# A change to a kernel

A Trainium2 kernel in Tile for eight cores. Each change is traced through the code before it is run; then its result is given, and at the end why.

## The inputs

From the reference program:

~~~python
kernel_name = 'mk_cond_resid_d2_seqx_r4_b4075b'
~~~

The reference program's inputs, by name, type and shape, before any split over the cores:

~~~text
x: bfloat16 [64, 64, 256]
cond_1024: bfloat16 [64, 256]
L0_cond_weight: bfloat16 [512, 512]
L0_cond_bias: bfloat16 [512]
L1_cond_gate_w: bfloat16 [768, 4]
L1_cond_gate_b: bfloat16 [4]
L1_cond_time_w: bfloat16 [256, 8]
L1_cond_time_b: bfloat16 [8]
L1_cond_ew1: bfloat16 [4, 256, 1024]
L1_cond_eb1: bfloat16 [4, 1024]
L1_cond_ew2: bfloat16 [4, 1024, 256]
L1_cond_eb2: bfloat16 [4, 256]
L1_cond_sw1: bfloat16 [256, 1024]
L1_cond_sb1: bfloat16 [1024]
L1_cond_sw2: bfloat16 [1024, 256]
L1_cond_sb2: bfloat16 [256]
~~~

## The kernel

This version passes the check below.

~~~python
import numpy as np
from contextlib import ExitStack
import concourse.bass as bass
from concourse import mybir
from concourse.libnrt import PhysicalAddress
from concourse.replica_groups import get_dma_mask_from_physical, logical_to_physical_core_id
BF = mybir.dt.bfloat16
F32 = mybir.dt.float32
ALU = mybir.AluOpType
ACT = mybir.ActivationFunctionType
ENG = mybir.EngineType
AX = mybir.AxisListType
TB = 8
T = 64
U = 256
E = 4
HEAD = 21
GROUPS = [(0, 8), (8, 21), (21, 32), (32, 42), (42, 50), (50, 57), (57, 64)]
WINDOW = 610.0
MM = 27.0
BLOCKS = [(0, 16), (16, 32), (32, 48), (48, 64)]
def live(g):
    t0, t1 = GROUPS[g]
    drop = (2,) if t1 <= HEAD else (1,) if t0 >= HEAD and t1 <= 2 * HEAD else ()
    return [e for e in (0, 1, 3, 2) if e not in drop]
def input_shard_spec():
    ax = ("core_a", "core_b", "hbm")
    return {"x": (ax, None, None), "cond_1024": (ax, None)}
def kernel(tc, ins, outs):
    nc = tc.nc
    out = outs[0]
    ng = len(GROUPS)
    with ExitStack() as es:
        cp = es.enter_context(tc.sbuf_pool(name="const", bufs=1))
        wk = es.enter_context(tc.sbuf_pool(name="work", bufs=2))
        x = ins["x"]
        xtok = cp.tile([128, 4, U], BF, name="xtok")
        w0 = cp.tile([128, 4, 512], BF, name="w0")
        w0d = ins["L0_cond_weight"][:, :].rearrange("(k p) n -> p k n", p=128)
        h0 = cp.tile([TB, U], BF, name="h0")
        brow = cp.tile([128, 512], BF, name="brow")
        rows = cp.tile([128, 128], BF, name="rows")
        def load_x(g, eng):
            eng.dma_start(out=xtok[:, g, :], in_=x[:, 16 * g:16 * g + 16, :].rearrange("b t u -> t b u"))
        nc.sync.dma_start(out=w0[:, 2:4, :], in_=w0d[:, 2:4, :])
        nc.scalar.dma_start(out=w0[:, 0:2, :], in_=w0d[:, 0:2, :])
        load_x(0, nc.sync)
        nc.scalar.dma_start(out=h0[:], in_=ins["cond_1024"][:, :])
        nc.vector.memset(brow[:], 0.0)
        nc.vector.memset(brow[0:1, 0:256], 1.0)
        nc.scalar.dma_start(out=brow[1:2, :], in_=ins["L0_cond_bias"][None, :])
        nc.scalar.preload_act_table_set("gelu_apprx_tanh_and_others")
        ident = cp.tile([128, 128], BF, name="ident")
        warm = cp.tile([128, 512], BF, name="warm")
        nc.gpsimd.memset(warm[:], 0.0)
        nc.gpsimd.memset(ident[:], 1.0)
        nc.gpsimd.affine_select(out=ident[:], in_=ident[:], compare_op=ALU.is_equal, fill=0.0, base=0,
                                pattern=[[-1, 128]], channel_multiplier=1)
        ones = cp.tile([128, 128], BF, name="ones")
        nc.gpsimd.memset(ones[:], 1.0)
        D0 = [[cp.tile([128, 8, 4], F32, name=f"d0_{q}{i}") for i in range(2)] for q in range(2)]
        for q in range(2):
            for i in range(2):
                nc.gpsimd.memset(D0[q][i][:, :, 0], 0.0)
                nc.gpsimd.memset(D0[q][i][:, :, 1], -1.0)
                nc.gpsimd.memset(D0[q][i][:, :, 3], 1.0)
        for g in range(1, 4):
            load_x(g, nc.sync)
        nc.vector.memset(rows[:], 0.0)
        nc.sync.dma_start(out=rows[0:32, :], in_=ins["L1_cond_eb1"][:, :].rearrange("e (c p) -> (e c) p", p=128))
        nc.sync.dma_start(out=rows[32:40, :], in_=ins["L1_cond_sb1"][:].rearrange("(c p) -> c p", p=128))
        nc.sync.dma_start(out=rows[40:48, :], in_=ins["L1_cond_eb2"][:, :].rearrange("e (c p) -> (e c) p", p=128))
        nc.sync.dma_start(out=rows[48:50, :], in_=ins["L1_cond_sb2"][:].rearrange("(c p) -> c p", p=128))
        w1 = [cp.tile([128, 2, 1024], BF, name=f"w1_{e}") for e in range(5)]
        w2 = [cp.tile([128, 8, U], BF, name=f"w2_{e}") for e in range(5)]
        for e in (4, 0, 1, 3, 2):
            a, b = (ins["L1_cond_sw1"][:, :], ins["L1_cond_sw2"][:, :]) if e == 4 else (ins["L1_cond_ew1"][e, :, :], ins["L1_cond_ew2"][e, :, :])
            nc.sync.dma_start(out=w1[e][:], in_=a.rearrange("(k p) n -> p k n", p=128))
            nc.sync.dma_start(out=w2[e][:], in_=b.rearrange("(k p) n -> p k n", p=128))
        rx = [cp.tile([64, 16, U], BF, name=f"rx{b}") for b in range(4)]
        for b in range(4):
            nc.sync.dma_start(out=rx[b][:], in_=warm[0:64, None, 0:U].to_broadcast([64, 16, U]))
        gw = cp.tile([128, 6, E], BF, name="gw")
        nc.gpsimd.dma_start(out=gw[:], in_=ins["L1_cond_gate_w"][:, :].rearrange("(a p) e -> p a e", p=128))
        tw = cp.tile([128, 2, 8], BF, name="tw")
        nc.gpsimd.dma_start(out=tw[:], in_=ins["L1_cond_time_w"][:, :].rearrange("(k p) e -> p k e", p=128))
        gb = cp.tile([TB, 12], BF, name="gb")
        nc.gpsimd.dma_start(out=gb[:, 0:4], in_=ins["L1_cond_gate_b"][None, :].broadcast_to([TB, 4]))
        nc.gpsimd.dma_start(out=gb[:, 4:12], in_=ins["L1_cond_time_b"][None, :].broadcast_to([TB, 8]))
        GT = cp.tile([128, 4, 2, E], BF, name="GT")
        gs = cp.tile([128, 6, E], F32, name="gs")
        nc.gpsimd.tensor_scalar(out=gs[:, 0:2, :], in0=gw[:, 0:2, :], scalar1=1.0 / 64, scalar2=None, op0=ALU.mult)
        nc.gpsimd.tensor_scalar(out=gs[:, 2:6, :], in0=gw[:, 2:6, :], scalar1=1.0 / 43, scalar2=None, op0=ALU.mult)
        nc.gpsimd.tensor_tensor(out=GT[:, 0], in0=gs[:, 0:2, :], in1=gs[:, 2:4, :], op=ALU.add)
        nc.gpsimd.tensor_tensor(out=GT[:, 1], in0=gs[:, 0:2, :], in1=gs[:, 4:6, :], op=ALU.add)
        nc.gpsimd.tensor_tensor(out=gs[:, 0:2, :], in0=gs[:, 0:2, :], in1=gs[:, 2:4, :], op=ALU.add)
        nc.gpsimd.tensor_tensor(out=GT[:, 2], in0=gs[:, 0:2, :], in1=gs[:, 4:6, :], op=ALU.add)
        nc.gpsimd.tensor_scalar(out=GT[:, 3], in0=GT[:, 2], scalar1=0.5, scalar2=None, op0=ALU.mult)
        xT = cp.tile([128, 2, T * TB], BF, name="xT")
        hT0 = cp.tile([128, 2, TB], BF, name="hT0")
        H0 = cp.tile([128, 2, TB], BF, name="H0")
        rowsT = cp.tile([128, 50], F32, name="rowsT")
        D1 = [cp.tile([128, 16, 4], F32, name=f"d1_{i}") for i in range(2)]
        hist = cp.tile([128, T, 16, 4], BF, name="hist")
        x1T = cp.tile([128, 2, T * TB], BF, name="x1T")
        base = cp.tile([128, 2, T * TB], BF, name="base")
        ysb = [cp.tile([128, 2, T * TB], BF, name=f"y{e}") for e in range(E)]
        prod = [cp.tile([128, 2, T * TB], BF, name=f"pr{e}") for e in range(E)]
        mine = [cp.tile([128, U], BF, name=f"mine{b}") for b in range(4)]
        S = cp.tile([128, 5, 16], BF, name="S")
        nc.gpsimd.memset(prod[2][:, :, 0:HEAD * TB], 0.0)
        nc.gpsimd.memset(prod[1][:, :, HEAD * TB:2 * HEAD * TB], 0.0)
        pR = es.enter_context(tc.psum_pool(name="pR", bufs=1))
        ps = es.enter_context(tc.psum_pool(name="ps", bufs=2))
        R = [[pR.tile([128, T, TB], F32, name=f"R{j}{q}") for q in range(2)] for j in range(2)]
        act_q, dve_q, pe_q = [], [], []
        clock = [0]
        held = {"l1": 0, "l2": 0, "hb": 0}
        def xpose(g, cut):
            p = ps.tile([128, 2, 128], BF, name="l2")
            held["l2"] += 1
            for k in range(2):
                nc.tensor.transpose(p[:, k, :], xtok[:, g, k * 128:(k + 1) * 128], ident[:])
            def copy(c0, c1):
                nc.vector.tensor_copy(xT[:, :, g * 128 + c0:g * 128 + c1], p[:, :, c0:c1])
                if c1 == 128:
                    held["l2"] -= 1
                    have[g] = clock[0]
            for c0, c1 in zip((0,) + cut, cut + (128,)):
                dve_q.append((200.0, lambda c0=c0, c1=c1: copy(c0, c1)))
        def pre(j, q, t0, t1, first):
            o = R[j][q][:, t0:t1, :]
            col = slice(j * 256 + q * 128, j * 256 + q * 128 + 128)
            res = []
            for i, (lhsT, rhs) in enumerate(((w0[:, 0, col], xT[:, 0, t0 * TB:t1 * TB]), (w0[:, 1, col], xT[:, 1, t0 * TB:t1 * TB]),
                                             (brow[:, col], ones[:, 0:(t1 - t0) * TB]))):
                res.append(((t1 - t0) * TB / 2.4 + 3, lambda: have.get(t0 // 16, 99) < clock[0],
                            lambda i=i, lhsT=lhsT, rhs=rhs: nc.tensor.matmul(o, lhsT=lhsT, rhs=rhs, start=first and i == 0, stop=False, skip_group_check=True)))
            return res
        have = {}
        always = lambda: True
        free = lambda slot: lambda: held[slot] < 2
        wp = ps.tile([128, 512], F32, name="l1")
        def keep_warm(n):
            for _ in range(n):
                nc.tensor.matmul(wp[:], lhsT=warm[:, 0:128], rhs=warm[:], start=True, stop=True)
        with tc.manual_schedule(engines={ENG.PE, ENG.DVE}):
            keep_warm(8)
            nc.vector.tensor_scalar(out=w0[:, 2:4, :], in0=w0[:, 2:4, :], scalar1=0.5, scalar2=None, op0=ALU.mult)
            xpose(0, (32,))
            p = ps.tile([128, 2, TB], BF, name="l2")
            for k in range(2):
                nc.tensor.transpose(p[:, k, :], h0[:, k * 128:(k + 1) * 128], ident[0:TB, 0:TB])
            dve_q.pop(0)[1]()
            nc.vector.tensor_scalar(out=H0[:], in0=p[:], scalar1=2.0, scalar2=None, op0=ALU.mult)
            nc.vector.tensor_copy(D1[0][:, :, 1:3], p[:].rearrange("p k b -> p (k b)")[:, :, None].to_broadcast([128, 16, 2]))
            dve_q.append((80.0, lambda: nc.vector.tensor_copy(hT0[:], p[:])))
            hflat = hT0[:].rearrange("p k b -> p (k b)")
            for q in range(2):
                for j in range(2):
                    for _, _, go in pre(j, q, 0, 4, True):
                        go()
        def ffn(g):
            t0, t1 = GROUPS[g]
            s = slice(t0 * TB, t1 * TB)
            n = (t1 - t0) * TB
            cpb = 4
            mm = n / 2.4 + 5.0
            blocks = [b for b, (u0, u1) in enumerate(BLOCKS) if u0 < t1 and t0 < u1]
            hs, p1, p2, done = {}, {}, {}, {}
            on_dve = lambda c: c < cpb and t1 < T
            def bias(e, c):
                def go():
                    if c % cpb and on_dve(c):
                        return
                    if c % cpb == 0:
                        held["l1"] += 1
                        p1[e] = ps.tile([128, cpb, n], F32, name="l1")
                    if c == 0:
                        hs[e] = wk.tile([128, 8, 104], BF, name="hs", bufs=4)
                        done[e] = []
                    if on_dve(c):
                        return
                    r0 = e * 8 + c
                    nc.tensor.matmul(p1[e][:, c % cpb:c % cpb + 2, :], lhsT=rows[:], rhs=ident[:, r0:r0 + 2, None].to_broadcast([128, 2, n]),
                                     start=(c % cpb == 0), stop=False, skip_group_check=True)
                return (0.0 if on_dve(c) else n / 1.2 + 4.0, free("l1") if c % cpb == 0 else always, go)
            def l1(e, c, k):
                def go():
                    nc.tensor.matmul(p1[e][:, c % cpb, :], lhsT=w1[e][:, k, c * 128:c * 128 + 128], rhs=x1T[:, k, s],
                                     start=(on_dve(c) and c % cpb == 0 and k == 0), stop=(k == 1), skip_group_check=True)
                    if c % cpb == cpb - 1 and k == 1:
                        pt = p1[e]
                        o = hs[e][:, c + 1 - cpb:c + 1, 0:n]
                        def gelu(src, slot):
                            held[slot] -= 1
                            nc.scalar.activation(out=o, in_=src, func=ACT.Gelu_apprx_tanh)
                            done[e].append(clock[0])
                        def add():
                            r0 = e * 8 + c + 1 - cpb
                            hb = wk.tile([128, cpb, 104], F32, name="hb", bufs=3)
                            held["l1"] -= 1
                            held["hb"] += 1
                            nc.vector.tensor_tensor(out=hb[:, :, 0:n], in0=pt[:], in1=rowsT[:, r0:r0 + cpb, None].to_broadcast([128, cpb, n]), op=ALU.add)
                            act_q.append((cpb * n / 1.2 + 52.0, lambda: gelu(hb[:, :, 0:n], "hb")))
                        if on_dve(c):
                            dve_q.append((cpb * n / 0.96 + 65.0, add))
                        else:
                            act_q.append((cpb * n / 1.2 + 52.0, lambda: gelu(pt[:], "l1")))
                return (mm, always, go)
            def l2(e, m, c):
                def ready():
                    return c > 0 or (len(done.get(e, ())) == 8 // cpb and done[e][-1] < clock[0] and (m == 1 or held["l2"] < 2))
                def go():
                    if m == 0 and c == 0:
                        held["l2"] += 1
                        p2[e] = ps.tile([128, 2, n], F32, name="l2")
                    pt = p2[e]
                    nc.tensor.matmul(pt[:, m, :], lhsT=w2[e][:, c, m * 128:m * 128 + 128], rhs=hs[e][:, c, 0:n], start=(c == 0), stop=(c == 7))
                    if m == 1 and c == 7:
                        def evac():
                            held["l2"] -= 1
                            for b in blocks:
                                todo[b] -= 1
                            if e == 4:
                                for k in range(2):
                                    nc.vector.scalar_tensor_tensor(out=base[:, k, s], in0=pt[:, k, :], scalar=rowsT[:, 48 + k:49 + k], in1=x1T[:, k, s],
                                                                   op0=ALU.add, op1=ALU.add)
                            else:
                                nc.vector.tensor_tensor(out=ysb[e][:, :, s], in0=pt[:], in1=rowsT[:, 40 + 2 * e:42 + 2 * e, None].to_broadcast([128, 2, n]), op=ALU.add)
                        dve_q.append(((2 * n if e == 4 else 2 * n) / 0.96 + (130.0 if e == 4 else 65.0), evac))
                return (mm, ready, go)
            order = [4] + live(g)
            res = []
            for i in range(len(order) + 1):
                if i < len(order):
                    for c0 in range(0, 8, cpb):
                        res += [bias(order[i], c) for c in range(c0, c0 + cpb, 2)]
                        res += [l1(order[i], c, k) for c in range(c0, c0 + cpb) for k in range(2)]
                if i > 0:
                    res += [l2(order[i - 1], m, c) for m in range(2) for c in range(8)]
            return res
        todo = [sum(1 + len(live(g)) for g, (t0, t1) in enumerate(GROUPS) if u0 < t1 and t0 < u1) for u0, u1 in BLOCKS]
        def run_pe(budget):
            while pe_q and budget >= 0.6 * pe_q[0][0] and pe_q[0][1]():
                cost, _, go = pe_q.pop(0)
                go()
                budget -= cost
            return budget
        def run_q(q, n_ready, budget):
            while q and n_ready > 0 and budget > 0:
                if q[0][0] > budget + 60:
                    break
                cost, go = q.pop(0)
                go()
                n_ready -= 1
                budget -= cost
        def x1_of(g):
            s = slice(*GROUPS[g])
            for k in range(2):
                v = lambda a: a[:, k, GROUPS[g][0] * TB:GROUPS[g][1] * TB].rearrange("p (t b) -> p t b", b=TB)
                nc.vector.scalar_tensor_tensor(out=v(x1T), in0=hist[:, s, k * TB:(k + 1) * TB, 3], scalar=0.5, in1=v(xT), op0=ALU.mult, op1=ALU.add)
        def region_sum(i, a, t0, t1):
            with nc.allow_low_precision(reason="fp32 sums, rounded once as matmul operands"):
                nc.vector.reduce_sum(S[:, i, :].rearrange("p (k b) -> p k b", b=TB), a[:, :, t0 * TB:t1 * TB].rearrange("p k (t b) -> p k b t", b=TB), axis=AX.X)
        def last_sum():
            with nc.allow_low_precision(reason="fp32 sums, rounded once as matmul operands"):
                nc.vector.reduce_sum(S[:, 4, :], hist[:, 57:62, :, 3].rearrange("p t j -> p j t"), axis=AX.X)
        smod = cp.tile([TB, 8], F32, name="smod")
        silu = cp.tile([128, 2, TB], BF, name="silu")
        th = cp.tile([128, 16], F32, name="th")
        def mod_act():
            nc.scalar.activation(out=th[:], in_=hflat, func=ACT.Tanh, scale=0.5)
        def mod_dve():
            nc.vector.tensor_scalar(out=th[:], in0=th[:], scalar1=0.5, scalar2=0.5, op0=ALU.mult, op1=ALU.add)
            nc.vector.tensor_tensor(out=silu[:].rearrange("p k b -> p (k b)"), in0=th[:], in1=hflat, op=ALU.mult)
        pm = []
        def mod_pe():
            held["l2"] += 1
            pm.append(ps.tile([TB, 8], F32, name="l2"))
            for k in range(2):
                nc.tensor.matmul(pm[0][:], lhsT=silu[:, k, :], rhs=tw[:, k, :], start=(k == 0), stop=(k == 1))
            def fin():
                held["l2"] -= 1
                nc.vector.tensor_tensor(out=smod[:], in0=pm[0][:], in1=gb[:, 4:12], op=ALU.add)
            g2 = cp.tile([TB, 4], F32, name="g2")
            dve_q.append((80.0, fin))
            dve_q.append((200.0, lambda: nc.vector.tensor_scalar(out=smod[:, 0:4], in0=smod[:, 0:4], scalar1=1.0, scalar2=None, op0=ALU.add)))
            dve_q.append((200.0, lambda: nc.vector.tensor_tensor(out=g2[:], in0=smod[:, 0:4], in1=gb[:, 0:4], op=ALU.mult)))
            dve_q.append((200.0, lambda: nc.vector.tensor_tensor(out=smod[:, 4:8], in0=smod[:, 4:8], in1=g2[:], op=ALU.add)))
        def rows_pe():
            held["l2"] += 1
            pr = ps.tile([128, 128], BF, name="l2")
            nc.tensor.transpose(pr[:], rows[:], ident[:])
            def fin():
                held["l2"] -= 1
                nc.vector.tensor_copy(rowsT[:], pr[:, 0:50])
            dve_q.append((110.0, fin))
        pz = []
        def gate_mm(r, k, lhsT, first=False, last=False):
            if not pz:
                held["l2"] += 1
                pz.append(ps.tile([TB, E], F32, name="l2"))
            nc.tensor.matmul(pz[0][:], lhsT=lhsT, rhs=GT[:, r, k, :], start=first, stop=last, skip_group_check=True)
        def gate_early():
            res = []
            for i, r in enumerate((0, 1, 2, 2, 3)):
                for k in range(2):
                    first = i == 0 and k == 0
                    res.append((MM, free("l2") if first else always, lambda r=r, k=k, i=i, first=first: gate_mm(r, k, S[:, i, k * TB:(k + 1) * TB], first=first)))
            return res
        def gate_late(t):
            for k in range(2):
                gate_mm(3, k, hist[:, t, k * TB:(k + 1) * TB, 3], last=(t == T - 1 and k == 1))
        gend = {t1: g for g, (t0, t1) in enumerate(GROUPS)}
        gend = {t1: g for g, (t0, t1) in enumerate(GROUPS)}
        with tc.manual_schedule(engines={ENG.PE, ENG.Activation, ENG.DVE}):
            for t in range(T):
                clock[0] = t
                par = t % 2
                for k in range(2):
                    rhs = H0[:, k, :] if t == 0 else hist[:, t - 1, k * TB:(k + 1) * TB, 3]
                    for q in range(2):
                        for j in range(2):
                            col = j * 256 + q * 128
                            nc.tensor.matmul(R[j][q][:, t, :], lhsT=w0[:, 2 + k, col:col + 128], rhs=rhs,
                                             start=False, stop=True, skip_group_check=True)
                for q in range(2):
                    nc.scalar.activation(out=D0[q][par][:, :, 2], in_=R[0][q][:, t, :], func=ACT.Tanh, scale=0.5)
                    nc.scalar.activation(out=D1[par][:, q * TB:(q + 1) * TB, 0:4:3].rearrange("p i j -> p j i"),
                                         in_=R[1][q][:, t, None, :].to_broadcast([128, 2, TB]), func=ACT.Tanh)
                for q in range(2):
                    nc.vector.tensor_tensor_scan(out=hist[:, t, q * TB:(q + 1) * TB, :].rearrange("p i j -> p (i j)"),
                                                 data0=D0[q][par][:].rearrange("p i j -> p (i j)"),
                                                 data1=D1[par][:, q * TB:(q + 1) * TB, :].rearrange("p i j -> p (i j)"),
                                                 initial=0.0, op0=ALU.mult, op1=ALU.add)
                if t + 1 < T:
                    nc.vector.tensor_scalar(out=D1[1 - par][:, :, 1:3], in0=hist[:, t, :, 3:4].to_broadcast([128, 16, 2]), scalar1=0.5, scalar2=None,
                                            op0=ALU.mult)
                if t == 0:
                    for g in range(4):
                        if g < 3:
                            pe_q.append((110.0, free("l2"), lambda g=g: xpose(g + 1, ())))
                        for q in range(2):
                            for j in range(2):
                                pe_q += pre(j, q, max(4, 16 * g), 16 * g + 16, False)
                if t == 1:
                    act_q.append((100, mod_act))
                if t == 2:
                    dve_q.append((150.0, mod_dve))
                if t == 4:
                    pe_q.insert(0, (2 * MM, free("l2"), mod_pe))
                if t == 6:
                    pe_q.append((56.0, free("l2"), rows_pe))
                for i, at, a, t0, t1 in ((0, 22, x1T, 0, 21), (1, 43, x1T, 21, 42), (3, 51, xT, 57, 64), (2, 58, x1T, 42, 57)):
                    if t == at:
                        dve_q.append((61.0 + 16 * (t1 - t0), lambda i=i, a=a, t0=t0, t1=t1: region_sum(i, a, t0, t1)))
                if t == 61:
                    dve_q.insert(0, (160.0, last_sum))
                na, nd = len(act_q), len(dve_q)
                if t == 62:
                    pe_q[0:0] = gate_early()
                if t == 63:
                    pe_q.insert(0, (2 * MM, always, lambda: gate_late(62)))
                left = run_pe(WINDOW if t >= 8 else 330.0)
                if t < 8 and left > 200:
                    keep_warm(1)
                run_q(act_q, na, 500.0)
                left = 540.0
                if t + 1 in gend:
                    g = gend[t + 1]
                    x1_of(g)
                    left -= 130.0 + 2 * TB * (GROUPS[g][1] - GROUPS[g][0])
                    pe_q += ffn(g)
                run_q(dve_q, nd, left)
        print("left over PE ns", sum(i[0] for i in pe_q), len(dve_q), len(act_q))
        wv = cp.tile([128, E, TB], BF, name="wv")
        def gate_ops():
            V = nc.vector
            til = lambda n, sh: cp.tile(sh, F32, name=n)
            z, d, q, den, pr, rank = (til(n, [TB, E]) for n in ("z", "d", "q", "den", "pr", "rank"))
            m, s2, gt, both = til("m", [TB, 1]), til("s2", [TB, 1]), til("gt", [TB, E, E]), til("both", [TB, 2 * E])
            wd = cp.tile([TB, E, TB], BF, name="wd")
            cmp = []
            for e in range(E):
                if e > 0:
                    cmp.append(lambda e=e: V.tensor_scalar(out=gt[:, e, 0:e], in0=z[:, 0:e], scalar1=z[:, e:e + 1], scalar2=None, op0=ALU.is_ge))
                cmp.append(lambda e=e: V.tensor_scalar(out=gt[:, e, e:E], in0=z[:, e:E], scalar1=z[:, e:e + 1], scalar2=None, op0=ALU.is_gt))
            def spread():
                pw = ps.tile([128, E, TB], F32, name="l2")
                nc.tensor.matmul(pw[:], lhsT=ones[0:TB, 0:128], rhs=wd[:], start=True, stop=True)
                V.tensor_copy(wv[:], pw[:])
            return [
                lambda: V.tensor_tensor(out=z[:], in0=pz[0][:], in1=smod[:, 0:4], op=ALU.mult),
                lambda: V.tensor_tensor(out=z[:], in0=z[:], in1=smod[:, 4:8], op=ALU.add),
                lambda: V.reduce_max(m[:], z[:], axis=AX.X),
                cmp[0],
                lambda: V.tensor_scalar(out=d[:], in0=z[:], scalar1=m[:, 0:1], scalar2=None, op0=ALU.subtract),
                lambda: nc.scalar.activation(out=q[:], in_=d[:], func=ACT.Tanh, scale=0.5),
            ] + cmp[1:] + [
                lambda: V.reduce_sum(rank[:], gt[:], axis=AX.X),
                lambda: V.tensor_scalar(out=den[:], in0=q[:], scalar1=-1.0, scalar2=1.0, op0=ALU.mult, op1=ALU.add),
                lambda: V.reciprocal(den[:], den[:]),
                lambda: V.scalar_tensor_tensor(out=pr[:], in0=q[:], scalar=1.0, in1=den[:], op0=ALU.add, op1=ALU.mult),
                lambda: V.scalar_tensor_tensor(out=both[:, 0:E], in0=rank[:], scalar=1.5, in1=pr[:], op0=ALU.is_lt, op1=ALU.mult),
                lambda: V.tensor_scalar(out=both[:, E:2 * E], in0=pr[:], scalar1=1e-8, scalar2=None, op0=ALU.mult),
                lambda: V.reduce_sum(s2[:], both[:], axis=AX.X),
                lambda: V.reciprocal(s2[:], s2[:]),
                lambda: V.scalar_tensor_tensor(out=wd[:], in0=both[:, 0:E, None].to_broadcast([TB, E, TB]), scalar=s2[:, 0:1],
                                               in1=ident[0:TB, None, 0:TB].to_broadcast([TB, E, TB]), op0=ALU.mult, op1=ALU.mult),
                spread,
            ]
        regions = {0: [(0, 512)], 1: [(0, 168), (336, 512)], 2: [(168, 512)], 3: [(0, 512)]}
        def products(b):
            for e in range(E):
                for lo, hi in regions[e]:
                    lo, hi = max(lo, b * 128), min(hi, b * 128 + 128)
                    if lo < hi:
                        nt = (hi - lo) // TB
                        v = lambda a: a[:, :, lo:hi].rearrange("p k (t b) -> p k t b", b=TB)
                        nc.vector.tensor_tensor(out=v(prod[e]), in0=v(ysb[e]), in1=wv[:, e, None, None, :].to_broadcast([128, 2, nt, TB]), op=ALU.mult)
        def combine(b):
            po = ps.tile([128, U], F32, name="l2")
            terms = [base] + prod
            for k in range(2):
                for i, a in enumerate(terms):
                    lhsT = a[:, k, b * 128:(b + 1) * 128]
                    nc.tensor.matmul(po[:, k * 128:(k + 1) * 128], lhsT=lhsT, rhs=ident[:], start=(i == 0), stop=(i == len(terms) - 1))
            nc.scalar.copy(mine[b][:], po[:])
        with tc.manual_schedule(engines={ENG.PE, ENG.Activation, ENG.DVE}):
            gate_late(T - 1)
            if dve_q:
                dve_q.pop(0)[1]()
            ops = gate_ops()
            nxt, ready, step, made = 0, 0, 0, {}
            while nxt < 4:
                clock[0] += 1
                step += 1
                na, nd = len(act_q), len(dve_q)
                if made.get(nxt, 999) < step:
                    combine(nxt)
                    nxt += 1
                run_pe(600.0)
                for _ in range((2, 3, 5, 5, 3, 3)[step - 1] if step <= 6 else 99):
                    if ops:
                        ops.pop(0)()
                if not ops and ready < 4 and todo[ready] == 0:
                    products(ready)
                    made[ready] = step
                    ready += 1
                for _ in range(na):
                    act_q.pop(0)[1]()
                for _ in range(min(nd, 1 if ops else 3)):
                    dve_q.pop(0)[1]()
        with tc.collective(replica_groups=[list(range(8))], shared_outs=[r[:] for r in rx], sems=4) as cc:
            for arm in tc.SwitchCoreId([ENG.Pool], n=128):
                rank = arm.logical % 8
                route = {}
                root = PhysicalAddress.from_phys(logical_to_physical_core_id(arm.logical - rank))
                if rank:
                    mask = get_dma_mask_from_physical(arm.pa.phys, root.phys)
                    engines = [i for i in range(16) if mask >> i & 1]
                    for b in range(4):
                        moves = []
                        for j, i in enumerate(engines):
                            moves.append(bass.RemoteDMATransfer(
                                pieces=[([bass.Src(mine[b][8 * t:8 * t + 8, :])],
                                         [bass.Dst(rx[b][8 * rank:8 * rank + 8, t, :], rid=arm.pa.rid, pnc=root.pnc, write_sem=cc.sems[b].sem)])
                                        for t in range(j, 16, len(engines))], dma_engine_mask=1 << i))
                        cc.remote_dma_fused(moves)
                else:
                    cc.wait_entry_barrier(synchronizes=[r[:] for r in rx])
                    n = sum(get_dma_mask_from_physical(logical_to_physical_core_id(arm.logical + r), root.phys).bit_count() for r in range(1, 8))
                    for b in range(4):
                        cc.wait_inc(cc.sems[b], n, acquire=[rx[b][:]])
        for b in range(4):
            ts = slice(16 * b, 16 * b + 16)
            nc.sync.dma_start(out=out[0:8, ts, :].rearrange("b t u -> t b u"), in_=mine[b][:])
            nc.sync.dma_start(out=out[8:64, ts, :], in_=rx[b][8:64, :, :])
~~~

## The check

Each version is built for the chip and then run in the instruction-level simulator with its race detector on. The run must end, and the outputs must be finite and agree with the reference within bounds. A version can fail by a data race, a semaphore race, a deadlock, NaN or inf, wrong values, a read of memory that it has not written, or a refusal by the build. The simulator fills memory that was never written with NaN and refuses most reads of bytes that still belong to an earlier tile. Tile gives a tile its slot at its first write; tiles of one tag take their slots in the order in which the code first writes them, while other ready work may be reordered; a deadlock over slots is found when the kernel is built.

## Change 1, to the kernel above

~~~diff
--- before.py
+++ after.py
@@ -15,9 +15,11 @@
 U = 256
 E = 4
 HEAD = 21
-GROUPS = [(0, 8), (8, 21), (21, 32), (32, 42), (42, 50), (50, 57), (57, 64)]
+GROUPS = [(0, 6), (6, 13), (13, 21), (21, 32), (32, 42), (42, 50), (50, 57), (57, 64)]
 WINDOW = 610.0
 MM = 27.0
+W1 = {4: 2, 0: 6, 1: 9, 3: 13, 2: 17}
+W2 = {4: 4, 0: 8, 1: 11, 3: 15, 2: 19}
 BLOCKS = [(0, 16), (16, 32), (32, 48), (48, 64)]
 def live(g):
     t0, t1 = GROUPS[g]
@@ -67,10 +69,6 @@
         for g in range(1, 4):
             load_x(g, nc.sync)
         nc.vector.memset(rows[:], 0.0)
-        nc.sync.dma_start(out=rows[0:32, :], in_=ins["L1_cond_eb1"][:, :].rearrange("e (c p) -> (e c) p", p=128))
-        nc.sync.dma_start(out=rows[32:40, :], in_=ins["L1_cond_sb1"][:].rearrange("(c p) -> c p", p=128))
-        nc.sync.dma_start(out=rows[40:48, :], in_=ins["L1_cond_eb2"][:, :].rearrange("e (c p) -> (e c) p", p=128))
-        nc.sync.dma_start(out=rows[48:50, :], in_=ins["L1_cond_sb2"][:].rearrange("(c p) -> c p", p=128))
         w1 = [cp.tile([128, 2, 1024], BF, name=f"w1_{e}") for e in range(5)]
         w2 = [cp.tile([128, 8, U], BF, name=f"w2_{e}") for e in range(5)]
         for e in (4, 0, 1, 3, 2):
@@ -80,6 +78,10 @@
         rx = [cp.tile([64, 16, U], BF, name=f"rx{b}") for b in range(4)]
         for b in range(4):
             nc.sync.dma_start(out=rx[b][:], in_=warm[0:64, None, 0:U].to_broadcast([64, 16, U]))
+        nc.gpsimd.dma_start(out=rows[0:32, :], in_=ins["L1_cond_eb1"][:, :].rearrange("e (c p) -> (e c) p", p=128))
+        nc.gpsimd.dma_start(out=rows[32:40, :], in_=ins["L1_cond_sb1"][:].rearrange("(c p) -> c p", p=128))
+        nc.gpsimd.dma_start(out=rows[40:48, :], in_=ins["L1_cond_eb2"][:, :].rearrange("e (c p) -> (e c) p", p=128))
+        nc.gpsimd.dma_start(out=rows[48:50, :], in_=ins["L1_cond_sb2"][:].rearrange("(c p) -> c p", p=128))
         gw = cp.tile([128, 6, E], BF, name="gw")
         nc.gpsimd.dma_start(out=gw[:], in_=ins["L1_cond_gate_w"][:, :].rearrange("(a p) e -> p a e", p=128))
         tw = cp.tile([128, 2, 8], BF, name="tw")
@@ -113,7 +115,7 @@
         pR = es.enter_context(tc.psum_pool(name="pR", bufs=1))
         ps = es.enter_context(tc.psum_pool(name="ps", bufs=2))
         R = [[pR.tile([128, T, TB], F32, name=f"R{j}{q}") for q in range(2)] for j in range(2)]
-        act_q, dve_q, pe_q = [], [], []
+        act_q, dve_q, pe_q, pre_q = [], [], [], []
         clock = [0]
         held = {"l1": 0, "l2": 0, "hb": 0}
         def xpose(g, cut):
@@ -140,17 +142,18 @@
         have = {}
         always = lambda: True
         free = lambda slot: lambda: held[slot] < 2
-        wp = ps.tile([128, 512], F32, name="l1")
         def keep_warm(n):
             for _ in range(n):
+                wp = ps.tile([128, 512], F32, name="l1")
                 nc.tensor.matmul(wp[:], lhsT=warm[:, 0:128], rhs=warm[:], start=True, stop=True)
         with tc.manual_schedule(engines={ENG.PE, ENG.DVE}):
             keep_warm(8)
             nc.vector.tensor_scalar(out=w0[:, 2:4, :], in0=w0[:, 2:4, :], scalar1=0.5, scalar2=None, op0=ALU.mult)
-            xpose(0, (32,))
+            xpose(0, (64,))
             p = ps.tile([128, 2, TB], BF, name="l2")
             for k in range(2):
                 nc.tensor.transpose(p[:, k, :], h0[:, k * 128:(k + 1) * 128], ident[0:TB, 0:TB])
+            keep_warm(1)
             dve_q.pop(0)[1]()
             nc.vector.tensor_scalar(out=H0[:], in0=p[:], scalar1=2.0, scalar2=None, op0=ALU.mult)
             nc.vector.tensor_copy(D1[0][:, :, 1:3], p[:].rearrange("p k b -> p (k b)")[:, :, None].to_broadcast([128, 16, 2]))
@@ -158,8 +161,9 @@
             hflat = hT0[:].rearrange("p k b -> p (k b)")
             for q in range(2):
                 for j in range(2):
-                    for _, _, go in pre(j, q, 0, 4, True):
+                    for _, _, go in pre(j, q, 0, 8, True):
                         go()
+            keep_warm(1)
         def ffn(g):
             t0, t1 = GROUPS[g]
             s = slice(t0 * TB, t1 * TB)
@@ -168,27 +172,28 @@
             mm = n / 2.4 + 5.0
             blocks = [b for b, (u0, u1) in enumerate(BLOCKS) if u0 < t1 and t0 < u1]
             hs, p1, p2, done = {}, {}, {}, {}
-            on_dve = lambda c: c < cpb and t1 < T
+            by_dve = {}
+            on_dve = lambda e, c: by_dve.get((e, c // cpb))
             def bias(e, c):
                 def go():
-                    if c % cpb and on_dve(c):
-                        return
+                    if c % cpb == 0:
+                        by_dve[e, c // cpb] = n <= 72 and not dve_q and clock[0] < T - 2
                     if c % cpb == 0:
                         held["l1"] += 1
                         p1[e] = ps.tile([128, cpb, n], F32, name="l1")
                     if c == 0:
                         hs[e] = wk.tile([128, 8, 104], BF, name="hs", bufs=4)
                         done[e] = []
-                    if on_dve(c):
+                    if on_dve(e, c):
                         return
                     r0 = e * 8 + c
                     nc.tensor.matmul(p1[e][:, c % cpb:c % cpb + 2, :], lhsT=rows[:], rhs=ident[:, r0:r0 + 2, None].to_broadcast([128, 2, n]),
                                      start=(c % cpb == 0), stop=False, skip_group_check=True)
-                return (0.0 if on_dve(c) else n / 1.2 + 4.0, free("l1") if c % cpb == 0 else always, go)
+                return (n / 1.2 + 4.0, lambda: c % cpb or (held["l1"] < 2 and clock[0] >= W1[e]), go)
             def l1(e, c, k):
                 def go():
                     nc.tensor.matmul(p1[e][:, c % cpb, :], lhsT=w1[e][:, k, c * 128:c * 128 + 128], rhs=x1T[:, k, s],
-                                     start=(on_dve(c) and c % cpb == 0 and k == 0), stop=(k == 1), skip_group_check=True)
+                                     start=(on_dve(e, c) and c % cpb == 0 and k == 0), stop=(k == 1), skip_group_check=True)
                     if c % cpb == cpb - 1 and k == 1:
                         pt = p1[e]
                         o = hs[e][:, c + 1 - cpb:c + 1, 0:n]
@@ -203,14 +208,14 @@
                             held["hb"] += 1
                             nc.vector.tensor_tensor(out=hb[:, :, 0:n], in0=pt[:], in1=rowsT[:, r0:r0 + cpb, None].to_broadcast([128, cpb, n]), op=ALU.add)
                             act_q.append((cpb * n / 1.2 + 52.0, lambda: gelu(hb[:, :, 0:n], "hb")))
-                        if on_dve(c):
+                        if on_dve(e, c):
                             dve_q.append((cpb * n / 0.96 + 65.0, add))
                         else:
                             act_q.append((cpb * n / 1.2 + 52.0, lambda: gelu(pt[:], "l1")))
                 return (mm, always, go)
             def l2(e, m, c):
                 def ready():
-                    return c > 0 or (len(done.get(e, ())) == 8 // cpb and done[e][-1] < clock[0] and (m == 1 or held["l2"] < 2))
+                    return c > 0 or (clock[0] >= W2[e] and len(done.get(e, ())) == 8 // cpb and done[e][-1] < clock[0] and (m == 1 or held["l2"] < 2))
                 def go():
                     if m == 0 and c == 0:
                         held["l2"] += 1
@@ -339,11 +344,11 @@
                                             op0=ALU.mult)
                 if t == 0:
                     for g in range(4):
-                        if g < 3:
-                            pe_q.append((110.0, free("l2"), lambda g=g: xpose(g + 1, ())))
                         for q in range(2):
                             for j in range(2):
-                                pe_q += pre(j, q, max(4, 16 * g), 16 * g + 16, False)
+                                pre_q += pre(j, q, max(8, 16 * g), 16 * g + 16, False)
+                if t < 3:
+                    pe_q.append((110.0, free("l2"), lambda g=t: xpose(g + 1, ())))
                 if t == 1:
                     act_q.append((100, mod_act))
                 if t == 2:
@@ -362,11 +367,16 @@
                     pe_q[0:0] = gate_early()
                 if t == 63:
                     pe_q.insert(0, (2 * MM, always, lambda: gate_late(62)))
-                left = run_pe(WINDOW if t >= 8 else 330.0)
-                if t < 8 and left > 200:
+                npre = 0
+                while npre < min(3, len(pre_q)) and pre_q[npre][1]():
+                    npre += 1
+                left = run_pe(WINDOW - 57.0 * npre)
+                if left > 250 and not held["l1"]:
                     keep_warm(1)
+                for _ in range(npre):
+                    pre_q.pop(0)[2]()
                 run_q(act_q, na, 500.0)
-                left = 540.0
+                left = 420.0
                 if t + 1 in gend:
                     g = gend[t + 1]
                     x1_of(g)
~~~

### Trace

1. The diff, hunk by hunk.
 - `GROUPS` grows from seven to eight; the first group is now (0, 6). The tables `W1` and `W2` gate steps by expert.
 - The four `rows` loads move from the sync queue to gpsimd, after the `rx` fills.
 - A `pre_q` list is added.
 - `wp` becomes one tile of tag "l1" per warm-up matmul.
 - The prologue uses `xpose(0, (64,))`, `pre(j, q, 0, 8, True)` and two more `keep_warm(1)` calls.
 - `on_dve` becomes a choice made in Python and stored in `by_dve`; `bias` and `l1` use it, and `bias` and `l2` also get clock gates.
 - In the t loop, `pre` work goes to `pre_q`, `xpose(g + 1)` is queued at t = 0, 1, 2, up to three `pre` items run after `run_pe`, and the DVE budget becomes 420.

2. `rows` loads. `nc.vector.memset(rows[:], 0.0)` still stands ahead of the four DMAs, and Tile orders the two writers. Readers are the bias matmuls and `rows_pe`, both traced later. This closes.

3. `wp` slots. Does a fresh "l1" tile per matmul starve the two slots? Each `wp` has one accessor, a PE matmul, so it is released when that ends. The Trainium skill's TensorE page states that matmuls complete in program order. In the loop the call is guarded by `not held["l1"]`, so every earlier `p1` has had its reader traced. PSUM stays at four R banks plus 2 + 2, which is 8. This closes.

4. Prologue. `pre(j, q, 0, 8, True)` reads `xT` columns 0 to 64. `dve_q.pop(0)[1]()` runs `copy(0, 64)` before it. The first matmul has start=True on a 2 KiB R bank. Later `pre` calls with start=False find their columns' bits clear and overwrite, as the PSUM page of the Trainium skill describes. This closes.

5. `pre_q` timing. At t = 0, `run_q(dve_q, 2, 420)` runs copy(64, 128) and the `hT0` copy, so have[0] = 0. At t = 1 to 4 the four chains for steps 8 to 16 are issued, ahead of t = 8. The transposes at t = 0, 1, 2 give have[1] = 1, have[2] = 2, have[3] = 3. Chains for 16 to 32 go at t = 5 to 8, for 32 to 48 at t = 9 to 12, and for 48 to 64 at t = 13 to 16. All precede their first use.

6. l2 slots at t = 0. `xpose(1)` takes a third l2 tile while two earlier ones have reads still in `dve_q`. Those reads are traced at the end of t = 0 on DVE and depend only on PE work ahead of the transpose. There is no cycle.

7. `by_dve` order. `bias(e, c)` with c % 4 == 0 sets the entry; `bias(e, c + 2)` and the `l1` items follow it in `pe_q`. When it is true, `start` is set on the chunk's first `l1`, which clears the bank, and the other columns overwrite. The largest `p1` is 4 × 88 × 4 = 1408 bytes, within a bank. This closes.

8. Who writes `rowsT` before its readers? The only writer is `fin` inside `rows_pe`: `nc.vector.tensor_copy(rowsT[:], pr[:, 0:50])`. It is queued by `if t == 6:` with `pe_q.append((56.0, free("l2"), rows_pe))`, an unchanged line. Readers are `add` (`rowsT[:, r0:r0 + cpb, None]`) and both branches of `evac`.

9. Where does `rows_pe` stand in `pe_q`? Before the change the first group ended at 8, so `pe_q += ffn(g)` ran at the end of t = 7, behind `rows_pe` from t = 6. Now `gend` has key 6, so at the end of t = 5 `pe_q += ffn(0)` runs, and at t = 6 `rows_pe` is appended behind the whole of ffn(0). `run_pe` pops only the head, so `rows_pe` waits for every item of ffn(0). That list holds experts 4, 0, 1, 3, and the l2 of expert 3 needs `clock[0] >= 15`. The writer therefore cannot be traced before t = 15.

10. Does any reader get traced earlier? Here n = 48.
 - t = 4: `mod_pe` puts four items (80, 200, 200, 200) in `dve_q`.
 - t = 5: the budget is 420 − 226 = 194, so only the first runs.
 - t = 6: three items remain, so `by_dve[4, 0]` and `by_dve[4, 1]` are False and the PE supplies the bias. PE budget is 610 − 171 = 439: the first chunk costs 288, the second starts. DVE runs two more items.
 - t = 7: the second chunk ends, and `bias(0, 0)` is blocked by held["l1"] = 2. ACT runs the first gelu, and DVE empties its queue.
 - t = 8: held["l1"] = 1 and `dve_q` is empty, so `by_dve[0, 0]` is True and, after eight `l1` matmuls, `add` enters `dve_q`.
 - t = 9: nd = 1, and the cost 4 × 48 / 0.96 + 65 = 265 is below 480, so `add` is emitted. It reads `rowsT[:, 0:4]`.

11. Could a different budget outcome save it? Even with every `by_dve` False, `evac` of expert 4 reads `rowsT[:, 48:50]`. Its l2 needs only `W2[4]` = 4 and both gelus done (t = 7 and t = 8), so it starts at t = 9 and `evac` follows a few steps later, still ahead of t = 15.

12. Does Tile mend the order? Dependencies follow trace order, so a write traced later becomes a write-after-read and waits for the reader. No other line writes `rowsT`, not even a memset. The DVE instruction therefore takes in a `cp` tile that nothing has written, and which has no slot from a first write.

13. Remaining places. `gate_early`, `last_sum` and the tail loop are unchanged. Groups (6, 13) and (13, 21) keep `live` at drop 2, since t1 ≤ 21, and `todo` is recomputed from `GROUPS`.

14. Weighing. The slot and PSUM suspicions close. The early read of `rowsT` is certain on every schedule, because the order of `pe_q` is fixed in Python. The forecast is a read of never-written memory, met at the first `add` of group 0; NaN downstream would only be its consequence.

Verdict before the run: it reads memory that it has not written, or goes out of bounds (chance of passing: 3 in 100).

### Result

The version read memory that it had not written, or went out of bounds.

~~~text
concourse.bass_interp.WorkerFailure: Worker process crashed during simulation: 1 (exit code 1), 2 (exit code 1), 3 (exit code 1), 4 (exit code 1), 5 (exit code 1), 6 (exit code 1), 7 (exit code 1), 8 (exit code 1)
Worker 1 raised RuntimeError: Attempt to read data for sbuf tensor rowsT_191 (id: 40) accessed memory that's uninitialized
(The other workers' errors are in this exception's `raised`, and on stderr.)
~~~

## Trying a fix

Steps 8 to 10 found this fault: the message's uninitialized `rowsT_191` is the `rowsT` tile, whose only writer, queued at `if t == 6:`, stands behind ffn(0) since `gend` has key 6. A repair must trace `rows_pe` before any item of ffn(0); placing it at the head of `pe_q` does so, and keeps the new `GROUPS`, `W1` and `W2`.

~~~diff
--- before.py
+++ after.py
@@ -357,5 +357,5 @@
                     pe_q.insert(0, (2 * MM, free("l2"), mod_pe))
                 if t == 6:
-                    pe_q.append((56.0, free("l2"), rows_pe))
+                    pe_q.insert(0, (56.0, free("l2"), rows_pe))
                 for i, at, a, t0, t1 in ((0, 22, x1T, 0, 21), (1, 43, x1T, 21, 42), (3, 51, xT, 57, 64), (2, 58, x1T, 42, 57)):
                     if t == at:
~~~

At t = 6 `held["l2"]` is 0, because the `fin` of `mod_pe` ran at t = 5, so `rows_pe` runs before the first item of ffn(0). Its copy stands third in `dve_q` after t = 6's 200 ns items are queued and runs by t = 7 or 8, and `dve_q` is first in, first out, so every `add` and `evac` follows it. The remaining risk is a later fault hidden so far, such as a backlog on the smaller 420 budget before `gate_early`; the counts leave room there. Chance of passing: 87 in 100.

The patched version passed the check.

The run confirms that `rows_pe` ahead of ffn(0) cures the fault in the simulator; the patched version was not run on a chip. It gives up no line of the change.

Two statements are false. "Its copy stands third in `dve_q`": three 200 ns items are ahead, so it is fourth; two run at t = 6, the copy at t = 7. "A repair must trace `rows_pe` before any item": `fin` need only precede the first reader.

## Why change 1 failed

Tile takes dependencies in trace order, so a write emitted later cannot supply an earlier read. In the passing kernel the first group ended at 8, so ffn(0) was queued at the end of t = 7, behind the writer. A chip would be harmed: the biases would be whatever bytes lay there (not run).

The trace in hindsight. Step 9 decided it; step 10's budgets recount correctly up to the `add` at t = 9. The message names no instruction, so that reader is likely rather than shown.

One statement is false. Step 11 says the l2 of expert 4 "needs only `W2[4]` = 4 and both gelus done". `ready` also requires `held["l2"] < 2` for m = 0, and the items stand behind both chunks of expert 0. The start at t = 9 still holds: 439 − 288 leaves 151.

The message reports uninitialized memory of a named sbuf tensor. The patched version, which differs only in where `rows_pe` enters `pe_q`, settles the slot and PSUM doubts of steps 3 to 7 for the simulator.

To carry over. When a change makes work enter a first-in first-out emission queue earlier, check that the write of every tile which that work reads is still emitted ahead of the first read of it, especially where the item that leads to the write is appended at a fixed loop step.
